# A change to a kernel

A Trainium2 kernel in raw Bass for eight cores. Each change is traced through the code before it is run; then its result is given, and at the end why.

## The inputs

The reference program's inputs, by name, type and shape, before any split over the cores:

~~~text
L0_attn_x: float32 [4, 4096, 1024]
L0_attn_wq: float32 [1024, 1024]
L0_attn_wk: float32 [256, 1024]
L0_attn_wv: float32 [256, 1024]
L0_attn_wo: float32 [1024, 1024]
L0_attn_q_norm_w: float32 [64]
L0_attn_k_norm_w: float32 [64]
L0_ffn_W_r: float32 [1024, 1024]
L0_ffn_W_k: float32 [1024, 1024]
L0_ffn_W_v: float32 [1024, 1024]
L0_ffn_mu_r: float32 [1024]
L0_ffn_mu_k: float32 [1024]
~~~

## The kernel

This version passes the check below. Parts that the changes do not touch are left out, as marked.

~~~python
import numpy as np
import concourse.bass as bass
import concourse.mybir as mybir
from concourse.bass_utils import run_bass_kernel_spmd
F32 = mybir.dt.float32
AF = mybir.ActivationFunctionType
ALU = mybir.AluOpType
AX = mybir.AxisListType
D = 1024
NCH = 8
NH = 16
B, L = 4, 4096
CORE_T = 2048
HALO = 16
TILE = 512
NT = CORE_T // TILE
KW = TILE + HALO
VW = TILE + 32
QB = 32
KB = 48
NPAIR = TILE // (2 * QB)
PAIR0 = [QB * (4 * (p // 2) + p % 2) for p in range(NPAIR)]
NEG = -1e30
NB = 11
SEG = 7
SLOTS = NB * SEG
NRING = 10
J_KV, J_Q, J_K, J_R, J_V, J_O = 0, 1, 3, 5, 7, 9
FIRST = {"xn": 0, "xk": 21, "xr": 35, "ka": 49, "o": 63}
TIDX = {"xn": 0, "xk": 1, "xr": 2, "ka": 3, "o": 4}
SEG_RAW = {0: 0, 2: 1, 5: 3}
SEG_S = {1: 2, 3: 3, 4: 1, 6: 4}
S_SEG = {1: 4, 2: 1, 3: 3, 4: 6}
def seg_at(t, k):
    return k if t > 0 or k not in (1, 2) else 3 - k
def seg_done(o):
    return 3 if o in (1, 2) else o + 1
def _mask(first):
    sl = np.array([2.0 ** (-0.5 * (h + 1)) for h in range(NH)], dtype=np.float64)
    m = np.full((4, QB, 2, 2, 2, KB), NEG, dtype=np.float64)
    for g in range(4):
        for par in range(2):
            for b in range(2):
                for i in range(QB):
                    for sub in range(2):
                        for j in range(i, i + 17):
                            if first and sub == 0 and j < 16:
                                continue
                            m[g, i, par, b, sub, j] = sl[4 * g + 2 * b + par] * (j - i - 16)
    return m.astype(np.float32).reshape(128, 8 * KB)
# ... lines 51 to 55 left out
    blk = np.zeros((128, 128), dtype=np.float32)
# ... lines 57 to 65 left out
def build_program():
    nc = bass.Bass("TRN2", target_bir_lowering=False)
    inp = lambda name, shape: nc.dram_tensor(name, shape, F32, kind="ExternalInput").ap()
    xin = inp("xin", [D, HALO + CORE_T])
    yout = nc.dram_tensor("yout", [D, CORE_T], F32, kind="ExternalOutput").ap()
    w_raw = inp("w_raw", [NB * 4 * 128, 1024])
    w_sum = nc.dram_tensor("w_sum", [NB * 4 * 128, 1024], F32, kind="Internal").ap()
# ... lines 73 to 83 left out
    sb = lambda name, shape: nc.alloc_sbuf_tensor(name, shape, F32).ap()
    pm = lambda name, shape: nc.alloc_psum_tensor(name, shape, F32).ap()
    xbuf = sb("xbuf", [128, NCH * TILE])
    xnbuf = sb("xnbuf", [128, NCH * (TILE + 1)])
    xrbuf = sb("xrbuf", [128, NCH * TILE])
    xkbuf = sb("xkbuf", [128, NCH * TILE])
    qbuf = sb("qbuf", [128, NCH * TILE])
# ... lines 91 to 99 left out
    aux = sb("aux", [128, 1024])
# ... lines 101 to 109 left out
    blk = sb("blk", [128, 128])
# ... lines 111 to 118 left out
    htmp = sb("htmp", [128, HALO])
    khsq = sb("khsq", [128, 2 * HALO])
    psA = pm("psA", [128, 512])
    psB = pm("psB", [128, 512])
    psC = pm("psC", [128, 512])
    psX = pm("psX", [128, 1024])
    psY = pm("psY", [128, 512])
    psZ = pm("psZ", [128, 1024])
    EPS_LN = scal[:, 0:1]
    EPS_RM = scal[:, 1:2]
    chunks = lambda b, w: b.rearrange("p (c t) -> p c t", t=w)
    X3 = chunks(xbuf, TILE)
    XNB = chunks(xnbuf, TILE + 1)
    XN = XNB[:, :, 1:TILE + 1]
    XP = XNB[:, :, 0:TILE]
    KA = XN
    XR3 = chunks(xrbuf, TILE)
    XK3 = chunks(xkbuf, TILE)
    Q4 = qbuf.rearrange("p (b u k v q) -> p b u k v q", b=2, u=2, v=2, q=QB)
    QS = chunks(qbuf, 2 * TILE)
    R3 = chunks(rbuf, TILE)
    K3 = chunks(kbuf, KW)
    VT3 = chunks(vtbuf, VW)
# ... lines 142 to 144 left out
    XH3 = chunks(xhbuf, HALO)
# ... lines 146 to 149 left out
    SRC = {"xn": XN, "xk": XK3, "xr": XR3, "ka": KA}
    BCAST = [psX[:, 0:512], psX[:, 512:1024], psY[:, 0:512], psZ[:, 512:1024]]
    stat = pbuf[0][:, 0:512]
    rows = pbuf[0][:, 0:512]
    def source(j):
        return "xn" if j < J_K else "xk" if j < J_R else "xr" if j < J_V else "ka" if j < J_O else "o"
    def out_view(j, m, n):
        if j == J_KV:
            return (K3, VT3)[m][:, :, HALO + 256 * n: HALO + 256 * n + 256]
        if j < J_K:
            return Q4[:, :, m, 8 * n:8 * n + 8, j - J_Q, :]
        buf = KA if j < J_R else R3
        c = 4 * m + 2 * ((j - 1) % 2)
        return buf[:, c:c + 2, 256 * n: 256 * n + 256]
    def q_chunk(c):
        return Q4[:, c % 2, c // 4, :, c // 2 % 2, :]
    by_block = lambda v: v.rearrange("p (k q) -> p k q", q=QB)
    by_block2 = lambda v: v.rearrange("p c (k q) -> p c k q", q=QB)
    opnd = lambda o: ring[:, 1024 * (o % NRING): 1024 * (o % NRING) + 1024]
# ... lines 169 to 171 left out
    w_count = lambda o: 16 * sum(1 for i in range(o % NRING, o + 1, NRING) if not is_sum0(i))
    st_count = lambda o: 16 * sum(1 for i in range(o % NRING, o + 1, NRING) if is_sum0(i))
    def c11_scalar(t, j):
        return 7 * t + min(j + 1, 7)
    sem = lambda name: nc.semaphore(name).__enter__()
    with nc.Block() as block:
        d_const, d_mask, d_xh, d_y = sem("d_const"), sem("d_mask"), sem("d_xh"), sem("d_y")
# ... lines 179 to 181 left out
        d_aux = sem("d_aux")
        d_w = [sem("d_w%d" % i) for i in range(NRING)]
        d_st = [sem("d_st%d" % i) for i in range(NRING)]
        t_seg, t_stat, t_halo, t_kvh, t_khms = sem("t_seg"), sem("t_stat"), sem("t_halo"), sem("t_kvh"), sem("t_khms")
        t_vtr, t_krms, t_qrms, t_rb = sem("t_vtr"), sem("t_krms"), sem("t_qrms"), sem("t_rb")
        t_qk, t_tr, t_pv = sem("t_qk"), sem("t_tr"), sem("t_pv")
        v_init, v_sum, v_fold, v_var, v_rstd, v_xm, v_xn = (sem("v_init"), sem("v_sum"), sem("v_fold"), sem("v_var"),
                                                           sem("v_rstd"), sem("v_xm"), sem("v_xn"))
        v_hvar, v_xh, v_kh = sem("v_hvar"), sem("v_xh"), sem("v_kh")
        v_xk, v_xr = sem("v_xk"), sem("v_xr")
        v_t = [sem("v_t%d" % (i + 1)) for i in range(4)]
        v_u2, v_c22a, v_c22, v_c21, v_c12, v_c11 = (sem("v_u2"), sem("v_c22a"), sem("v_c22"), sem("v_c21"),
                                                    sem("v_c12"), sem("v_c11"))
# ... lines 195 to 198 left out
        s_kvh, s_khsq, s_khstd = sem("s_kvh"), sem("s_khsq"), sem("s_khstd")
        s_s1, s_c11, s_ka, s_sig = sem("s_s1"), sem("s_c11"), sem("s_ka"), sem("s_sig")
# ... lines 201 to 203 left out
        def sync_program(SY):
# ... lines 205 to 208 left out
            def load(o):
                t, j, s = o // SLOTS, (o % SLOTS) // SEG, o % SEG
                if is_sum0(o):
                    return
                p = o - NRING
                if p >= 0:
                    SY.wait_ge(t_seg, seg_done(p))
                    if p < SLOTS:
                        if p % SEG == 0:
                            SY.wait_ge(v_sum, 4 * (p // SEG) + 3)
                        elif p % SEG in (1, 2):
                            SY.wait_ge(v_sum, 4 * (p // SEG) + 4)
                        if is_sum0(p):
                            SY.wait_ge(d_st[p % NRING], st_count(p))
                if s in SEG_RAW:
                    src = raw_dram(j, SEG_RAW[s])
                else:
                    src = sum_dram(j, SEG_S[s])
                    first = SEG * j + s
                    SY.wait_ge(d_st[first % NRING], st_count(first))
                SY.dma_start(out=opnd(o), in_=src).then_inc(d_w[o % NRING], 16)
            def load_aux(j):
                if j > 0:
                    SY.wait_ge(v_sum, 4 * (j - 1) + 3)
                    SY.wait_ge(t_kvh, 2)
                SY.dma_start(out=aux[:, :], in_=raw_dram(j, 2)).then_inc(d_aux, 16)
            def store_sum(j, i):
                o = SEG * j + S_SEG[i]
                SY.wait_ge(v_sum, 4 * j + i)
                SY.dma_start(out=sum_dram(j, i), in_=opnd(o)).then_inc(d_st[o % NRING], 16)
            def store_y(t, j, m, n):
                c = 4 * m + 2 * (j - J_O)
                if (m, n) == (0, 0):
                    SY.wait_ge(v_c11, 4 * t + j - J_V + 1)
                else:
                    SY.wait_ge(g_stage, 3 * (4 * t + j - J_V) + {(1, 1): 1, (1, 0): 2, (0, 1): 3}[m, n])
                SY.dma_start(out=yout3[:, c:c + 2, TILE * t + 256 * n:TILE * t + 256 * n + 256],
                             in_=R3[:, c:c + 2, 256 * n:256 * n + 256]).then_inc(d_y, 16)
# ... lines 247 to 298 left out
        def tensor_program(T):
            def ln_stat(t):
                T.wait_ge(v_fold, 2 * t + 3)
                T.matmul(psX[:, 0:512], onesd[:, :], XK3[:, 4, :], start=True, stop=True)
                T.wait_ge(v_fold, 2 * t + 4)
                T.matmul(psX[:, 512:1024], onesd[:, :], XK3[:, 0, :], start=True, stop=True).then_inc(t_stat, 1)
            def moving(name, u, n):
                if name == "o":
                    return [Q4[:, c % 2, u, 8 * n:8 * n + 8, c // 2, :] for c in range(4)]
                return [SRC[name][:, 4 * u + c, 256 * n:256 * n + 256] for c in range(4)]
            def segment(t, k):
                j, s = k // SEG, k % SEG
                o, bi = SLOTS * t + k, NB * t + j
                name = source(j)
                ti = 5 * t + TIDX[name]
                if is_sum0(o):
                    T.wait_ge(v_sum, 4 * j + SEG_S[s])
                else:
                    T.wait_ge(d_w[o % NRING], w_count(o))
                if s == 0:
                    bank, mov = A3, moving(name, 0, 0)
                    if name == "xn" and j == J_KV:
                        T.wait_ge(v_xn, 2 * t + 4 if t else 1)
                    elif j == J_K:
                        T.wait_ge(v_xk, 8 * t + 8)
                    elif j == J_R:
                        T.wait_ge(v_xr, 8 * t + 8)
                    elif j == J_V:
                        T.wait_ge(s_ka, 8 * t + 8)
                    elif j == J_O:
                        T.wait_ge(s_o, NPAIR * t + NPAIR)
                    if bi > 0:
                        if 1 <= j <= J_V:
                            T.wait_ge(s_c11, c11_scalar(t, j - 1))
                        else:
                            T.wait_ge(v_c11, 4 * t + max(j - J_V, 0))
                elif s == 1:
                    bank, mov = C3, [T3D[1][:, ch, :] for ch in range(4)]
                    T.wait_ge(v_t[1], ti + 1)
                    T.wait_ge(v_c21, bi)
                elif s == 2:
                    bank, mov = A3, moving(name, 1, 0)
                    T.wait_ge(s_s1, bi + 1)
                    if o == 2:
                        T.wait_ge(v_xn, 2)
                elif s == 3:
                    bank, mov = C3, [T3D[2][:, ch, :] for ch in range(4)]
                    T.wait_ge(v_t[2], ti + 1)
                    T.wait_ge(v_u2, bi + 1)
                elif s == 4:
                    bank, mov = B3, [T3D[0][:, ch, :] for ch in range(4)]
                    T.wait_ge(v_t[0], ti + 1)
                    T.wait_ge(v_c12, bi)
                elif s == 5:
                    bank, mov = C3, [T3D[3][:, ch, :] for ch in range(4)]
                    T.wait_ge(v_t[3], ti + 1)
                    T.wait_ge(v_c22a, bi + 1)
                else:
                    bank, mov = B3, moving(name, 1, 1)
                    T.wait_ge(v_c22, bi + 1)
                w = opnd(o)
                for ch in range(4):
                    for co in range(2):
                        out = by_block(bank[:, co, :]) if name == "o" and s in SEG_RAW else bank[:, co, :]
                        mm = T.matmul(out, w[:, 256 * ch + 128 * co: 256 * ch + 128 * co + 128], mov[ch], start=(s in (0, 1, 4) and ch == 0 and co == 0),
                                      stop=(ch == 3), skip_group_check=True)
                mm.then_inc(t_seg, 1)
            def qk(t, p):
                if p == 0:
# ... lines 368 to 381 left out
            def transposes(t, p):
                T.wait_ge(v_norm, NPAIR * t + p + 1)
                T.wait_ge(s_pt, NPAIR * t + p)
                for kv in range(4):
                    tr = T.transpose(psY[:, 128 * kv:128 * kv + 128], pbuf[p % 2][:, 128 * kv:128 * kv + 128],
                                     ident[:, :])
                tr.then_inc(t_tr, 1)
            def pv(t, p):
                T.wait_ge(s_pt, NPAIR * t + p + 1)
                T.wait_ge(s_o, NPAIR * t + p)
                for b in range(2):
                    for sub in range(2):
                        for par in range(2):
                            out = psZ[64 * par:64 * par + 64, 512 * sub + 128 * b:512 * sub + 128 * b + 128]
                            vc = 256 * p + 128 * b + 64 * par
                            mm = T.matmul(out, vbuf[64 * sub:64 * sub + KB, vc:vc + 64],
                                          ptbuf[64 * sub:64 * sub + KB, 256 * par + 128 * b:256 * par + 128 * b + 128],
                                          start=True, stop=True, tile_position=(64 * sub, 64 * par))
                mm.then_inc(t_pv, 1)
            def rms_rows(ci, a, group, first, last):
                return T.matmul(psZ[32 * group:32 * group + 32, 0:512], sel[:, 32 * a:32 * a + 32], R3[:, ci, :],
                                start=first, stop=last, tile_position=(0, 32 * group), skip_group_check=True)
            def rms_bcast(group, a, out):
                return T.matmul(out, selT[32 * group:32 * group + 32, 128 * a:128 * a + 128],
                                rows[32 * group:32 * group + 32, :], start=True, stop=True,
                                tile_position=(32 * group, 0))
            def kv_halo(m):
                for co in range(2):
                    for ci in range(NCH):
                        w = (opnd(0) if ci < 4 else opnd(2)) if m == 0 else (aux if ci < 4 else opnd(5))
                        cc = 256 * (ci % 4) + 128 * co
                        mm = T.matmul(psZ[:, HALO * (2 * m + co):HALO * (2 * m + co) + HALO], w[:, cc:cc + 128],
                                      XH3[:, ci, :], start=(ci == 0), stop=(ci == NCH - 1))
                mm.then_inc(t_kvh, 1)
            T.wait_ge(v_init, 1)
            T.wait_ge(d_xh, 16)
            T.wait_ge(s_hsq, 1)
            for ci in range(NCH):
                T.matmul(psY[:, 0:HALO], onesd[:, :], XH3[:, ci, :], start=(ci == 0), stop=(ci == NCH - 1))
            for ci in range(NCH):
                mm = T.matmul(psY[:, HALO:2 * HALO], onesd[:, :], XHSQ3[:, ci, :], start=(ci == 0), stop=(ci == NCH - 1))
            mm.then_inc(t_halo, 1)
            for h, (mean, msq) in enumerate(((psX[:, 0:256], psX[:, 512:768]), (psB[:, 0:256], psC[:, 0:256]))):
                if h == 1:
                    T.wait_ge(v_xh, 1)
                    T.wait_ge(d_w[0], w_count(0))
                    T.wait_ge(d_w[2], w_count(2))
                    kv_halo(0)
                T.wait_ge(v_fold, 2 * h + 1)
                T.matmul(mean, onesd[:, :], XK3[:, 4, 256 * h:256 * h + 256], start=True, stop=True)
                T.wait_ge(v_fold, 2 * h + 2)
                T.matmul(msq, onesd[:, :], XK3[:, 0, 256 * h:256 * h + 256], start=True, stop=True).then_inc(t_stat, 1)
            for t in range(NT):
                for k in range(SLOTS):
                    if t == 0 and k == 2:
                        T.wait_ge(d_aux, 16)
                        T.wait_ge(d_w[5], w_count(5))
                        kv_halo(1)
                    if t == 0 and k == 3:
                        T.wait_ge(d_const, 16 * 8)
                        T.wait_ge(s_khsq, 1)
                        T.matmul(psZ[:, 64:96], blk[:, :], khsq[:, :], start=True, stop=True).then_inc(t_khms, 1)
                    if k == 9:
                        T.wait_ge(v_c21, NB * t + 1)
                        T.wait_ge(v_c12, NB * t + 1)
                        if t == 0:
                            T.wait_ge(s_kvh, 2)
                        else:
                            T.wait_ge(v_hcopy, t)
                        T.wait_ge(v_xm, 2 * t + 4)
                        for p in range(NPAIR):
                            for b in range(2):
# ... lines 454 to 478 left out
                    if k == 26:
# ... lines 480 to 482 left out
                        rms_bcast(2, 1, psY[:, 0:512])
                        rms_bcast(3, 1, psZ[:, 512:1024]).then_inc(t_rb, 1)
                    if k == 27:
                        T.wait_ge(v_app, 10 * t + 8)
                        rms_bcast(0, 1, psX[:, 0:512])
                        rms_bcast(1, 1, psX[:, 512:1024]).then_inc(t_rb, 1)
                    if 29 <= k <= 50 and (k - 29) % 3 == 0:
                        qk(t, (k - 29) // 3)
# ... lines 491 to 494 left out
                    if k == 55 and t + 1 < NT:
                        T.wait_ge(v_sub, NPAIR * (t + 1))
                        ln_stat(t + 1)
                    segment(t, seg_at(t, k))
        def vector_program(V):
            def make_sum(j, i):
                o = SEG * j + S_SEG[i]
                p = o - NRING
                if p >= 0:
                    V.wait_ge(t_seg, seg_done(p))
                    if is_sum0(p):
                        V.wait_ge(d_st[p % NRING], st_count(p))
                a11, a12, a22 = SEG * j, SEG * j + 2, SEG * j + 5
                s1, s2 = SEG * j + S_SEG[1], SEG * j + S_SEG[2]
                if i == 1:
                    V.wait_ge(d_aux, 16 * (j + 1))
                    V.wait_ge(d_w[a22 % NRING], w_count(a22))
                    op = V.tensor_tensor(opnd(o), aux[:, :], opnd(a22), op=ALU.add)
                elif i == 2:
                    V.wait_ge(d_w[a11 % NRING], w_count(a11))
                    op = V.tensor_tensor(opnd(o), opnd(s1), opnd(a11), op=ALU.subtract)
                elif i == 3:
                    op = V.tensor_tensor(opnd(o), opnd(a11), aux[:, :], op=ALU.subtract)
                else:
                    V.wait_ge(d_w[a12 % NRING], w_count(a12))
                    op = V.tensor_tensor(opnd(o), opnd(a12), opnd(s2), op=ALU.subtract)
                op.then_inc(v_sum, 1)
            def ln_fold(t, part):
                XKV = xkbuf.rearrange("p (s c t) -> p s c t", s=2, t=TILE)
                if part == 0:
                    V.wait_ge(s_sq, 2 * t + 8)
                    V.tensor_tensor(XK3[:, 0:4, :], XK3[:, 0:4, :], XK3[:, 4:8, :], op=ALU.add)
                elif part == 1:
                    V.tensor_tensor(XK3[:, 4:8, :], X3[:, 0:4, :], X3[:, 4:8, :], op=ALU.add)
                elif part == 2:
                    V.tensor_tensor(XKV[:, :, 0:2, :], XKV[:, :, 0:2, :], XKV[:, :, 2:4, :], op=ALU.add)
                else:
                    V.tensor_tensor(XKV[:, :, 0, :], XKV[:, :, 0, :], XKV[:, :, 1, :], op=ALU.add).then_inc(v_fold, 2)
            def ln_var(t):
                V.wait_ge(s_m2, t + 2)
                V.tensor_tensor(stat, psX[:, 512:1024], stat, op=ALU.subtract).then_inc(v_var, 1)
            def ln_rstd(t):
                V.wait_ge(s_std, t + 2)
                V.reciprocal(stat, stat)
            def ln_center(t, half):
                x = X3[:, 4 * half:4 * half + 4, :]
                V.wait_ge(s_m2, t + 2)
                V.tensor_tensor(x, x, psX[:, 0:512].unsqueeze(1).broadcast_to([128, 4, 512]),
                                op=ALU.subtract).then_inc(v_xm, 1)
            def ln_scale(t, half):
                V.tensor_tensor(XN[:, 4 * half:4 * half + 4, :], X3[:, 4 * half:4 * half + 4, :],
                                stat.unsqueeze(1).broadcast_to([128, 4, 512]), op=ALU.mult).then_inc(v_xn, 1)
            def shift_diff(half):
                c = slice(4 * half, 4 * half + 4)
                V.tensor_tensor(XR3[:, c, :], XN[:, c, :], XP[:, c, :], op=ALU.subtract)
            def mix(dst, mu, c, done):
                V.scalar_tensor_tensor(dst[:, c, :], XR3[:, c, :], mu[:, c:c + 1], XP[:, c, :],
                                       op0=ALU.mult, op1=ALU.add).then_inc(done, 1)
            def make_t_o(t, i):
                V.wait_ge(t_seg, SLOTS * t + FIRST["o"] - (2, 5, 3, 1)[i])
                V.wait_ge(s_o, NPAIR * t + NPAIR)
                for b in range(2):
                    o = lambda u, n: Q4[:, b, u, 8 * n:8 * n + 8, :, :]
                    T = [tbuf[x].rearrange("p (v b k q) -> p b k v q", v=2, b=2, q=QB)[:, b] for x in range(4)]
# ... lines 559 to 567 left out
            def make_t(t, name, i):
                if name == "o":
                    make_t_o(t, i)
                    return
                src = SRC[name]
                f = FIRST[name]
                if t > 0 or name != "xn":
                    V.wait_ge(t_seg, SLOTS * t + f - (2, 5, 3, 1)[i])
                if i == 0:
                    if name == "ka":
                        V.wait_ge(s_ka, 8 * t + 8)
                    op = V.tensor_tensor(T3D[0], src[:, 0:4, 256:512], src[:, 0:4, 0:256], op=ALU.subtract)
                elif i == 1:
                    op = V.tensor_tensor(T3D[1], src[:, 4:8, 256:512], T3D[0], op=ALU.subtract)
                elif i == 2:
                    op = V.tensor_tensor(T3D[2], src[:, 4:8, 256:512], src[:, 0:4, 256:512], op=ALU.subtract)
                else:
                    op = V.tensor_tensor(T3D[3], src[:, 4:8, 0:256], T3D[1], op=ALU.subtract)
                op.then_inc(v_t[i], 1)
            def evacuate(t, k):
                j, s = k // SEG, k % SEG
                shaped = by_block2 if J_Q <= j < J_K else lambda v: v
                bi = NB * t + j
                staged = j >= J_V
                after = 3 * (4 * t + max(j - J_V, 0) - 1) if (j == 0 and t > 0) or j > J_V else None
                if s in (0, 2) and not (s == 2 and staged):
                    return
                V.wait_ge(t_seg, seg_done(SEG * bi + s))
                if s == 1:
                    V.wait_ge(s_s1, bi + 1)
                    if after is not None:
                        V.wait_ge(g_stage, after + 3)
                    V.tensor_tensor(U2V, S1V, C3, op=ALU.add).then_inc(v_u2, 1)
                elif s == 2:
                    dst = out_view(j, 0, 0)
                    if j < J_O:
                        V.wait_ge(s_sig, 6 * t + 6)
                        V.tensor_tensor(dst, A3, dst, op=ALU.mult).then_inc(v_c11, 1)
                    else:
                        V.wait_ge(g_x, 8 * t + 4 * (j - J_O) + 1)
                        V.tensor_tensor(dst, A3, dst, op=ALU.add).then_inc(v_c11, 1)
                elif s == 3:
                    if after is not None:
                        V.wait_ge(g_stage, after + 1)
                    V.tensor_tensor(C22V, S1V, C3, op=ALU.add).then_inc(v_c22a, 1)
                elif s == 4:
                    V.tensor_tensor(C22V if staged else out_view(j, 1, 1), shaped(C22V), shaped(B3),
                                    op=ALU.add).then_inc(v_c22, 1)
                elif s == 5:
                    V.tensor_tensor(S1V if staged else out_view(j, 1, 0), shaped(S1V), shaped(C3),
                                    op=ALU.add).then_inc(v_c21, 1)
                else:
                    V.tensor_tensor(U2V if staged else out_view(j, 0, 1), shaped(U2V), shaped(B3),
                                    op=ALU.add).then_inc(v_c12, 1)
# ... lines 622 to 636 left out
            def softmax_b(t, p):
                P3 = pbuf[p % 2].rearrange("p (s k) -> p s k", k=64)[:, :, 0:KB]
                V.wait_ge(s_exp, NPAIR * t + p + 1)
                V.tensor_reduce(psum_l[:, 0:8], P3, axis=AX.X, op=ALU.add)
                V.drain()
                V.reciprocal(psum_l[:, 8:16], psum_l[:, 0:8])
                V.drain()
                V.tensor_tensor(P3, P3, psum_l[:, 8:16].unsqueeze(-1).broadcast_to([128, 8, KB]),
                                op=ALU.mult).then_inc(v_norm, 1)
# ... lines 646 to 650 left out
            MEAN, MSQ = (psX[:, 0:256], psB[:, 0:256]), (psX[:, 512:768], psC[:, 0:256])
            def add_quarter(h, i):
                tk = slice(256 * h, 256 * h + 256)
                V.wait_ge(d_x0[4 * h + i], 16)
                if i == 1:
                    V.wait_ge(d_x0[4 * h], 16)
                V.tensor_tensor(AX2[:, :, tk], X3[:, 0:2, tk] if i == 1 else AX2[:, :, tk],
                                X3[:, 2 * i:2 * i + 2, tk], op=ALU.add)
                V.wait_ge(s_sq, 4 * h + i + 1)
                V.tensor_tensor(AS2[:, :, tk], XK3[:, 0:2, tk] if i == 1 else AS2[:, :, tk],
                                XK3[:, 2 * i:2 * i + 2, tk], op=ALU.add)
                V.drain()
            def fold_half(h):
                tk = slice(256 * h, 256 * h + 256)
                V.tensor_tensor(XK3[:, 4, tk], AX2[:, 0, tk], AX2[:, 1, tk], op=ALU.add).then_inc(v_fold, 1)
                V.tensor_tensor(XK3[:, 0, tk], AS2[:, 0, tk], AS2[:, 1, tk], op=ALU.add).then_inc(v_fold, 1)
            def var_half(h):
                st = stat[:, 256 * h:256 * h + 256]
                V.wait_ge(s_m2, h + 1)
                V.tensor_tensor(st, MSQ[h], st, op=ALU.subtract).then_inc(v_var, 1)
            def center_piece(h, c):
                x = X3[:, c:c + 4, 256 * h:256 * h + 256]
                V.tensor_tensor(x, x, MEAN[h].unsqueeze(1).broadcast_to([128, 4, 256]),
                                op=ALU.subtract).then_inc(v_xm, 1)
            def rstd_half(h):
                st = stat[:, 256 * h:256 * h + 256]
                V.wait_ge(s_std, h + 1)
                V.reciprocal(st, st)
                V.drain()
            def scale_piece(h, c):
                tk = slice(256 * h, 256 * h + 256)
                V.tensor_tensor(XN[:, c:c + 4, tk], X3[:, c:c + 4, tk],
                                stat[:, tk].unsqueeze(1).broadcast_to([128, 4, 256]), op=ALU.mult).then_inc(v_xn, 1)
            for i in range(1, 4):
                add_quarter(0, i)
            fold_half(0)
            V.wait_ge(s_hm2, 1)
            V.tensor_tensor(htmp[:, :], psY[:, HALO:2 * HALO], htmp[:, :], op=ALU.subtract).then_inc(v_hvar, 1)
            V.tensor_tensor(XH3, XH3, psY[:, 0:HALO].unsqueeze(1).broadcast_to([128, NCH, HALO]), op=ALU.subtract)
            add_quarter(1, 1)
            V.wait_ge(s_hstd, 1)
            V.reciprocal(htmp[:, :], htmp[:, :])
            V.drain()
            V.tensor_tensor(XH3, XH3, htmp[:, :].unsqueeze(1).broadcast_to([128, NCH, HALO]),
                            op=ALU.mult).then_inc(v_xh, 1)
            V.drain()
            V.tensor_copy(XNB[:, :, 0], XH3[:, :, HALO - 1])
            var_half(0)
            center_piece(0, 0)
            add_quarter(1, 2)
            rstd_half(0)
            scale_piece(0, 0)
            center_piece(0, 4)
            add_quarter(1, 3)
            fold_half(1)
            scale_piece(0, 4)
            make_sum(0, 1)
            V.drain()
            make_sum(0, 2)
            var_half(1)
            center_piece(1, 0)
            center_piece(1, 4)
            rstd_half(1)
            scale_piece(1, 0)
            scale_piece(1, 4)
            V.drain()
            make_t(0, "xn", 0)
            V.drain()
            make_t(0, "xn", 1)
            for t in range(NT):
                for k in range(SLOTS):
                    V.drain()
                    if k > 0:
                        evacuate(t, seg_at(t, k - 1))
                    elif t > 0:
                        evacuate(t - 1, SLOTS - 1)
                    if t == 0:
# ... lines 728 to 746 left out
                    if t == 0 and k == 4:
# ... lines 748 to 751 left out
                        V.scalar_tensor_tensor(K3[:, :, 0:HALO], K3[:, :, 0:HALO], knw[:, 0:1], KHSQ3,
                                               op0=ALU.mult, op1=ALU.mult).then_inc(v_kh, 1)
                    if t == 0:
                        if k in (2, 3):
# ... lines 756 to 760 left out
                    elif 1 <= k < 9:
                        mix(XR3, mur, k - 1, v_xr)
                    if k == 20:
                        V.tensor_copy(XNB[:, :, 0], XNB[:, :, TILE])
                    if k == 24:
                        V.wait_ge(s_rrows, t + 1)
                        V.reciprocal(rows, rows).then_inc(v_rrows, 1)
                    if k == 25:
                        V.wait_ge(t_rb, 3 * t + 1)
                        for c in range(2):
                            V.scalar_tensor_tensor(K3[:, c, HALO:KW], K3[:, c, HALO:KW], knw[:, 0:1],
                                                   psX[:, 512 * c:512 * c + 512], op0=ALU.mult,
                                                   op1=ALU.mult).then_inc(v_app, 1)
                        for c in range(2):
                            V.scalar_tensor_tensor(q_chunk(4 + c), q_chunk(4 + c), qnw[:, 0:1],
                                                   by_block(BCAST[2 + c]), op0=ALU.mult,
                                                   op1=ALU.mult).then_inc(v_app, 1)
                    if k == 26:
                        V.wait_ge(t_rb, 3 * t + 2)
# ... lines 780 to 793 left out
                    if t + 1 < NT:
# ... lines 795 to 803 left out
                        if k in (65, 66):
                            if k == 65:
                                V.wait_ge(t_seg, SLOTS * t + 63)
                            ln_scale(t + 1, k - 65)
                        if k in (67, 68):
# ... lines 809 to 814 left out
        def scalar_program(S):
            def evacuate(t, k):
                j, s = k // SEG, k % SEG
                bi = NB * t + j
                if s == 0:
                    S.wait_ge(t_seg, seg_done(SEG * bi))
                    if bi > 0:
                        if j == 0 or j > J_V:
                            S.wait_ge(g_stage, 3 * (4 * t + max(j - J_V, 0) - 1) + 2)
                        else:
                            S.wait_ge(v_c21, bi)
                    S.copy(s1buf[:, :], psA[:, :]).then_inc(s_s1, 1)
                elif s == 2 and j < J_V:
                    S.wait_ge(t_seg, seg_done(SEG * bi + 2))
                    dst = out_view(j, 0, 0)
                    if j < J_K:
                        S.copy(dst, A3 if j == J_KV else by_block2(A3)).then_inc(s_c11, 1)
                    elif j < J_R:
                        S.activation(dst, A3, AF.Relu).then_inc(s_c11, 1)
                        S.drain()
                        S.activation(dst, dst, AF.Square).then_inc(s_ka, 1)
                    else:
                        S.activation(dst, A3, AF.Sigmoid).then_inc(s_c11, 1)
                elif s in (4, 5, 6) and J_K <= j < J_V:
                    done, m, n = {4: (v_c22, 1, 1), 5: (v_c21, 1, 0), 6: (v_c12, 0, 1)}[s]
                    dst = out_view(j, m, n)
                    S.wait_ge(done, bi + 1)
                    if j < J_R:
                        S.activation(dst, dst, AF.Relu)
                        S.drain()
                        S.activation(dst, dst, AF.Square).then_inc(s_ka, 1)
                    else:
                        S.activation(dst, dst, AF.Sigmoid).then_inc(s_sig, 1)
            def ln_square(t, half):
                c = slice(4 * half, 4 * half + 4)
                S.wait_ge(d_x[half], 16 * t)
                S.activation(XK3[:, c, :], X3[:, c, :], AF.Square).then_inc(s_sq, 1)
            def ln_m2(t):
                S.wait_ge(t_stat, t + 2)
                S.activation(stat, psX[:, 0:512], AF.Square).then_inc(s_m2, 1)
            def ln_std(t):
                S.wait_ge(v_var, t + 2)
                S.activation(stat, stat, AF.Sqrt, bias=EPS_LN).then_inc(s_std, 1)
            S.dma_start(out=XH3, in_=xin3[:, :, 0:HALO]).then_inc(d_xh, 16)
            S.dma_start(out=scal[:, :], in_=c_scal[:, :]).then_inc(d_scal, 16)
            def square_quarter(h, i):
                tk = slice(256 * h, 256 * h + 256)
                S.wait_ge(d_x0[4 * h + i], 16)
                S.activation(XK3[:, 2 * i:2 * i + 2, tk], X3[:, 2 * i:2 * i + 2, tk], AF.Square).then_inc(s_sq, 1)
            def m2_half(h, mean):
                S.wait_ge(t_stat, h + 1)
                S.activation(stat[:, 256 * h:256 * h + 256], mean, AF.Square).then_inc(s_m2, 1)
            def std_half(h):
                st = stat[:, 256 * h:256 * h + 256]
                S.wait_ge(v_var, h + 1)
                S.activation(st, st, AF.Sqrt, bias=EPS_LN).then_inc(s_std, 1)
# ... lines 871 to 877 left out
            square_quarter(1, 1)
            S.wait_ge(v_hvar, 1)
            S.wait_ge(d_scal, 16)
            S.activation(htmp[:, :], htmp[:, :], AF.Sqrt, bias=EPS_LN).then_inc(s_hstd, 1)
            m2_half(0, psX[:, 0:256])
            square_quarter(1, 2)
# ... lines 884 to 887 left out
            for t in range(NT):
                for k in range(SLOTS):
                    if k > 0:
                        evacuate(t, seg_at(t, k - 1))
                    if t == 0 and k == 2:
                        S.wait_ge(t_kvh, 2)
                        S.copy(K3[:, :, 0:HALO], psZ[:, 0:32].rearrange("p (c t) -> p c t", t=HALO)).then_inc(s_kvh, 1)
                        S.copy(VT3[:, :, 0:HALO],
                               psZ[:, 32:64].rearrange("p (c t) -> p c t", t=HALO)).then_inc(s_kvh, 1)
                        S.drain()
                        S.activation(KHSQ3, K3[:, :, 0:HALO], AF.Square).then_inc(s_khsq, 1)
                    if t == 0 and k == 3:
                        S.wait_ge(t_khms, 1)
                        S.activation(khsq[:, :], psZ[:, 64:96], AF.Sqrt, bias=EPS_RM).then_inc(s_khstd, 1)
                    if k == 9:
                        S.wait_ge(v_c12, NB * t + 1)
                        S.wait_ge(d_y, 16 * 8 * t)
                        S.drain()
                        S.activation(R3[:, 6:8, :], K3[:, :, HALO:KW], AF.Square).then_inc(s_ksq, 1)
                        S.wait_ge(t_vtr, t + 1)
                        S.copy(vbuf[:, 0:1024], psX[:, :])
                        S.copy(vbuf[:, 1024:2048], psZ[:, :]).then_inc(s_v, 1)
                    if k in (15, 21):
                        S.drain()
                    if k == 15:
                        S.wait_ge(v_c12, NB * t + 2)
                        S.activation(by_block2(R3[:, 0:2, :]), Q4[:, :, 0, :, 0, :], AF.Square).then_inc(s_qsq, 1)
                        S.activation(by_block2(R3[:, 4:6, :]), Q4[:, :, 1, :, 0, :], AF.Square).then_inc(s_qsq, 1)
                    if k == 21:
                        S.wait_ge(t_krms, t + 1)
                        S.wait_ge(v_c21, NB * t + 3)
                        S.activation(by_block2(R3[:, 6:8, :]), Q4[:, :, 1, :, 1, :], AF.Square).then_inc(s_qsq, 1)
                        S.wait_ge(v_c12, NB * t + 3)
# ... lines 921 to 979 left out
_NC_CACHE = [None]
def _operands(wt, cols):
    out = []
    for m in range(2):
        for kh in range(2):
            w = wt[512 * kh:512 * kh + 512, cols[m]:cols[m] + 256]
            out.append(w.reshape(4, 128, 256).transpose(1, 0, 2).reshape(128, 1024))
    return out
def kernel(L0_attn_x, L0_attn_wq, L0_attn_wk, L0_attn_wv, L0_attn_wo,
# ... lines 989 to 999 left out
    qnw = f32c(np.tile(np.asarray(L0_attn_q_norm_w), 2)[:, None])
    knw = f32c(np.tile(np.asarray(L0_attn_k_norm_w), 2)[:, None])
    mur = f32c(np.asarray(L0_ffn_mu_r).reshape(NCH, 128).T)
    muk = f32c(np.asarray(L0_ffn_mu_k).reshape(NCH, 128).T)
    scal = f32c(np.tile(np.array([1e-5, 0.01], dtype=np.float32), (128, 1)))
# ... lines 1005 to 1031 left out
~~~

## The check

Each version is built for the chip and then run in the instruction-level simulator with its race detector on. The run must end, and the outputs must be finite and agree with the reference within bounds. A version can fail by a data race, a semaphore race, a deadlock, NaN or inf, wrong values, a read of memory that it has not written, or a refusal by the build. The simulator fills memory that was never written with NaN and refuses most reads of bytes that still belong to an earlier tile.

## Change 1, to the kernel above

~~~diff
--- before.py
+++ after.py
@@ -29,12 +29,13 @@
 FIRST = {"xn": 0, "xk": 21, "xr": 35, "ka": 49, "o": 63}
 TIDX = {"xn": 0, "xk": 1, "xr": 2, "ka": 3, "o": 4}
 SEG_RAW = {0: 0, 2: 1, 5: 3}
+SEG_OF = {0: 0, 1: 2, 3: 5}
 SEG_S = {1: 2, 3: 3, 4: 1, 6: 4}
 S_SEG = {1: 4, 2: 1, 3: 3, 4: 6}
-def seg_at(t, k):
-    return k if t > 0 or k not in (1, 2) else 3 - k
+DIRECT = [(0, 0), (2, 0), (1, 1), (3, 1), (2, 0), (0, 0), (3, 1), (1, 1)]
+HW = HALO + TILE // 2
 def seg_done(o):
-    return 3 if o in (1, 2) else o + 1
+    return {0: 5, 2: 7, 5: 6}.get(o, 0) if o < SEG else o + 1
 def _mask(first):
     sl = np.array([2.0 ** (-0.5 * (h + 1)) for h in range(NH)], dtype=np.float64)
     m = np.full((4, QB, 2, 2, 2, KB), NEG, dtype=np.float64)
@@ -84,7 +85,7 @@
     sb = lambda name, shape: nc.alloc_sbuf_tensor(name, shape, F32).ap()
     pm = lambda name, shape: nc.alloc_psum_tensor(name, shape, F32).ap()
     xbuf = sb("xbuf", [128, NCH * TILE])
-    xnbuf = sb("xnbuf", [128, NCH * (TILE + 1)])
+    xnbuf = sb("xnbuf", [128, NCH * KW])
     xrbuf = sb("xrbuf", [128, NCH * TILE])
     xkbuf = sb("xkbuf", [128, NCH * TILE])
     qbuf = sb("qbuf", [128, NCH * TILE])
@@ -128,9 +129,9 @@
     EPS_RM = scal[:, 1:2]
     chunks = lambda b, w: b.rearrange("p (c t) -> p c t", t=w)
     X3 = chunks(xbuf, TILE)
-    XNB = chunks(xnbuf, TILE + 1)
-    XN = XNB[:, :, 1:TILE + 1]
-    XP = XNB[:, :, 0:TILE]
+    XNB = chunks(xnbuf, KW)
+    XN = XNB[:, :, HALO:KW]
+    XP = XNB[:, :, HALO - 1:KW - 1]
     KA = XN
     XR3 = chunks(xrbuf, TILE)
     XK3 = chunks(xkbuf, TILE)
@@ -182,12 +183,12 @@
         d_aux = sem("d_aux")
         d_w = [sem("d_w%d" % i) for i in range(NRING)]
         d_st = [sem("d_st%d" % i) for i in range(NRING)]
-        t_seg, t_stat, t_halo, t_kvh, t_khms = sem("t_seg"), sem("t_stat"), sem("t_halo"), sem("t_kvh"), sem("t_khms")
+        t_seg, t_stat, t_halo, t_khms = sem("t_seg"), sem("t_stat"), sem("t_halo"), sem("t_khms")
         t_vtr, t_krms, t_qrms, t_rb = sem("t_vtr"), sem("t_krms"), sem("t_qrms"), sem("t_rb")
         t_qk, t_tr, t_pv = sem("t_qk"), sem("t_tr"), sem("t_pv")
         v_init, v_sum, v_fold, v_var, v_rstd, v_xm, v_xn = (sem("v_init"), sem("v_sum"), sem("v_fold"), sem("v_var"),
                                                            sem("v_rstd"), sem("v_xm"), sem("v_xn"))
-        v_hvar, v_xh, v_kh = sem("v_hvar"), sem("v_xh"), sem("v_kh")
+        v_hvar, v_kh = sem("v_hvar"), sem("v_kh")
         v_xk, v_xr = sem("v_xk"), sem("v_xr")
         v_t = [sem("v_t%d" % (i + 1)) for i in range(4)]
         v_u2, v_c22a, v_c22, v_c21, v_c12, v_c11 = (sem("v_u2"), sem("v_c22a"), sem("v_c22"), sem("v_c21"),
@@ -212,7 +213,8 @@
                     return
                 p = o - NRING
                 if p >= 0:
-                    SY.wait_ge(t_seg, seg_done(p))
+                    if seg_done(p) > 0:
+                        SY.wait_ge(t_seg, seg_done(p))
                     if p < SLOTS:
                         if p % SEG == 0:
                             SY.wait_ge(v_sum, 4 * (p // SEG) + 3)
@@ -230,7 +232,7 @@
             def load_aux(j):
                 if j > 0:
                     SY.wait_ge(v_sum, 4 * (j - 1) + 3)
-                    SY.wait_ge(t_kvh, 2)
+                    SY.wait_ge(t_seg, 4)
                 SY.dma_start(out=aux[:, :], in_=raw_dram(j, 2)).then_inc(d_aux, 16)
             def store_sum(j, i):
                 o = SEG * j + S_SEG[i]
@@ -318,7 +320,7 @@
                 if s == 0:
                     bank, mov = A3, moving(name, 0, 0)
                     if name == "xn" and j == J_KV:
-                        T.wait_ge(v_xn, 2 * t + 4 if t else 1)
+                        T.wait_ge(v_xn, 2 * t + 4)
                     elif j == J_K:
                         T.wait_ge(v_xk, 8 * t + 8)
                     elif j == J_R:
@@ -338,13 +340,11 @@
                     T.wait_ge(v_c21, bi)
                 elif s == 2:
                     bank, mov = A3, moving(name, 1, 0)
-                    T.wait_ge(s_s1, bi + 1)
-                    if o == 2:
-                        T.wait_ge(v_xn, 2)
+                    T.wait_ge(s_s1, bi)
                 elif s == 3:
                     bank, mov = C3, [T3D[2][:, ch, :] for ch in range(4)]
                     T.wait_ge(v_t[2], ti + 1)
-                    T.wait_ge(v_u2, bi + 1)
+                    T.wait_ge(v_u2, bi)
                 elif s == 4:
                     bank, mov = B3, [T3D[0][:, ch, :] for ch in range(4)]
                     T.wait_ge(v_t[0], ti + 1)
@@ -352,7 +352,7 @@
                 elif s == 5:
                     bank, mov = C3, [T3D[3][:, ch, :] for ch in range(4)]
                     T.wait_ge(v_t[3], ti + 1)
-                    T.wait_ge(v_c22a, bi + 1)
+                    T.wait_ge(v_c22a, bi)
                 else:
                     bank, mov = B3, moving(name, 1, 1)
                     T.wait_ge(v_c22, bi + 1)
@@ -405,14 +405,32 @@
                 return T.matmul(out, selT[32 * group:32 * group + 32, 128 * a:128 * a + 128],
                                 rows[32 * group:32 * group + 32, :], start=True, stop=True,
                                 tile_position=(32 * group, 0))
-            def kv_halo(m):
-                for co in range(2):
-                    for ci in range(NCH):
-                        w = (opnd(0) if ci < 4 else opnd(2)) if m == 0 else (aux if ci < 4 else opnd(5))
-                        cc = 256 * (ci % 4) + 128 * co
-                        mm = T.matmul(psZ[:, HALO * (2 * m + co):HALO * (2 * m + co) + HALO], w[:, cc:cc + 128],
-                                      XH3[:, ci, :], start=(ci == 0), stop=(ci == NCH - 1))
-                mm.then_inc(t_kvh, 1)
+            def direct(i):
+                quad, kh = DIRECT[i]
+                half = i // 4
+                T.wait_ge(v_xn, 2 * half + kh + 1)
+                if quad == 2:
+                    T.wait_ge(d_aux, 16)
+                    w = aux
+                else:
+                    T.wait_ge(d_w[SEG_OF[quad]], w_count(SEG_OF[quad]))
+                    w = opnd(SEG_OF[quad])
+                kv = quad // 2
+                for ch in range(4):
+                    c = 4 * kh + ch
+                    for co in range(2):
+                        if half == 0:
+                            out = (psZ[:, 512 * co:512 * co + HW] if kv == 0 else (psA, psY)[co][:, 0:HW])
+                            mov = XNB[:, c, 0:HW]
+                        else:
+                            col = 512 * kv + 256 * co
+                            out = psX[:, col:col + 256]
+                            mov = XNB[:, c, HW:KW]
+                        first = i in (0, 1, 4, 5) and ch == 0 and (half == 0 or co == 0)
+                        mm = T.matmul(out, w[:, 256 * ch + 128 * co:256 * ch + 128 * co + 128], mov,
+                                      start=first, stop=(i in (2, 3, 6, 7) and ch == 3), skip_group_check=True)
+                if i > 0:
+                    mm.then_inc(t_seg, 1)
             T.wait_ge(v_init, 1)
             T.wait_ge(d_xh, 16)
             T.wait_ge(s_hsq, 1)
@@ -423,24 +441,23 @@
             mm.then_inc(t_halo, 1)
             for h, (mean, msq) in enumerate(((psX[:, 0:256], psX[:, 512:768]), (psB[:, 0:256], psC[:, 0:256]))):
                 if h == 1:
-                    T.wait_ge(v_xh, 1)
-                    T.wait_ge(d_w[0], w_count(0))
-                    T.wait_ge(d_w[2], w_count(2))
-                    kv_halo(0)
+                    direct(0)
                 T.wait_ge(v_fold, 2 * h + 1)
                 T.matmul(mean, onesd[:, :], XK3[:, 4, 256 * h:256 * h + 256], start=True, stop=True)
                 T.wait_ge(v_fold, 2 * h + 2)
                 T.matmul(msq, onesd[:, :], XK3[:, 0, 256 * h:256 * h + 256], start=True, stop=True).then_inc(t_stat, 1)
+            for i in range(1, 4):
+                direct(i)
+            T.wait_ge(v_xm, 2)
+            T.wait_ge(v_var, 1)
+            direct(4)
+            T.wait_ge(d_const, 16 * 8)
+            T.wait_ge(s_khsq, 1)
+            T.matmul(psZ[:, 64:96], blk[:, :], khsq[:, :], start=True, stop=True).then_inc(t_khms, 1)
+            for i in range(5, 8):
+                direct(i)
             for t in range(NT):
                 for k in range(SLOTS):
-                    if t == 0 and k == 2:
-                        T.wait_ge(d_aux, 16)
-                        T.wait_ge(d_w[5], w_count(5))
-                        kv_halo(1)
-                    if t == 0 and k == 3:
-                        T.wait_ge(d_const, 16 * 8)
-                        T.wait_ge(s_khsq, 1)
-                        T.matmul(psZ[:, 64:96], blk[:, :], khsq[:, :], start=True, stop=True).then_inc(t_khms, 1)
                     if k == 9:
                         T.wait_ge(v_c21, NB * t + 1)
                         T.wait_ge(v_c12, NB * t + 1)
@@ -495,13 +512,15 @@
                     if k == 55 and t + 1 < NT:
                         T.wait_ge(v_sub, NPAIR * (t + 1))
                         ln_stat(t + 1)
-                    segment(t, seg_at(t, k))
+                    if t > 0 or k >= SEG:
+                        segment(t, k)
         def vector_program(V):
             def make_sum(j, i):
                 o = SEG * j + S_SEG[i]
                 p = o - NRING
                 if p >= 0:
-                    V.wait_ge(t_seg, seg_done(p))
+                    if seg_done(p) > 0:
+                        V.wait_ge(t_seg, seg_done(p))
                     if is_sum0(p):
                         V.wait_ge(d_st[p % NRING], st_count(p))
                 a11, a12, a22 = SEG * j, SEG * j + 2, SEG * j + 5
@@ -590,11 +609,19 @@
                 bi = NB * t + j
                 staged = j >= J_V
                 after = 3 * (4 * t + max(j - J_V, 0) - 1) if (j == 0 and t > 0) or j > J_V else None
+                if bi == 0:
+                    if s == 6:
+                        V.wait_ge(t_seg, 6)
+                        V.tensor_copy(VT3[:, 0, HW:KW], psX[:, 512:768]).then_inc(v_c21, 1)
+                        V.tensor_copy(VT3[:, 1, HW:KW], psX[:, 768:1024]).then_inc(v_c12, 1)
+                        V.wait_ge(t_seg, 7)
+                        V.tensor_copy(K3[:, :, HW:KW], psX[:, 0:512].rearrange("p (c t) -> p c t", c=2)).then_inc(v_c22, 1)
+                    return
                 if s in (0, 2) and not (s == 2 and staged):
                     return
                 V.wait_ge(t_seg, seg_done(SEG * bi + s))
                 if s == 1:
-                    V.wait_ge(s_s1, bi + 1)
+                    V.wait_ge(s_s1, bi)
                     if after is not None:
                         V.wait_ge(g_stage, after + 3)
                     V.tensor_tensor(U2V, S1V, C3, op=ALU.add).then_inc(v_u2, 1)
@@ -691,29 +718,28 @@
             V.wait_ge(s_hstd, 1)
             V.reciprocal(htmp[:, :], htmp[:, :])
             V.drain()
-            V.tensor_tensor(XH3, XH3, htmp[:, :].unsqueeze(1).broadcast_to([128, NCH, HALO]),
-                            op=ALU.mult).then_inc(v_xh, 1)
-            V.drain()
-            V.tensor_copy(XNB[:, :, 0], XH3[:, :, HALO - 1])
+            V.tensor_tensor(XNB[:, :, 0:HALO], XH3, htmp[:, :].unsqueeze(1).broadcast_to([128, NCH, HALO]),
+                            op=ALU.mult)
             var_half(0)
             center_piece(0, 0)
-            add_quarter(1, 2)
             rstd_half(0)
             scale_piece(0, 0)
             center_piece(0, 4)
+            V.drain()
+            scale_piece(0, 4)
+            add_quarter(1, 2)
             add_quarter(1, 3)
             fold_half(1)
-            scale_piece(0, 4)
+            var_half(1)
+            center_piece(1, 0)
+            rstd_half(1)
+            scale_piece(1, 0)
+            center_piece(1, 4)
+            V.drain()
+            scale_piece(1, 4)
             make_sum(0, 1)
             V.drain()
             make_sum(0, 2)
-            var_half(1)
-            center_piece(1, 0)
-            center_piece(1, 4)
-            rstd_half(1)
-            scale_piece(1, 0)
-            scale_piece(1, 4)
-            V.drain()
             make_t(0, "xn", 0)
             V.drain()
             make_t(0, "xn", 1)
@@ -721,7 +747,7 @@
                 for k in range(SLOTS):
                     V.drain()
                     if k > 0:
-                        evacuate(t, seg_at(t, k - 1))
+                        evacuate(t, k - 1)
                     elif t > 0:
                         evacuate(t - 1, SLOTS - 1)
                     if t == 0:
@@ -761,7 +787,7 @@
                     elif 1 <= k < 9:
                         mix(XR3, mur, k - 1, v_xr)
                     if k == 20:
-                        V.tensor_copy(XNB[:, :, 0], XNB[:, :, TILE])
+                        V.tensor_copy(XNB[:, :, HALO - 1], XNB[:, :, KW - 1])
                     if k == 24:
                         V.wait_ge(s_rrows, t + 1)
                         V.reciprocal(rows, rows).then_inc(v_rrows, 1)
@@ -816,6 +842,8 @@
             def evacuate(t, k):
                 j, s = k // SEG, k % SEG
                 bi = NB * t + j
+                if bi == 0:
+                    return
                 if s == 0:
                     S.wait_ge(t_seg, seg_done(SEG * bi))
                     if bi > 0:
@@ -888,12 +916,13 @@
             for t in range(NT):
                 for k in range(SLOTS):
                     if k > 0:
-                        evacuate(t, seg_at(t, k - 1))
+                        evacuate(t, k - 1)
                     if t == 0 and k == 2:
-                        S.wait_ge(t_kvh, 2)
-                        S.copy(K3[:, :, 0:HALO], psZ[:, 0:32].rearrange("p (c t) -> p c t", t=HALO)).then_inc(s_kvh, 1)
-                        S.copy(VT3[:, :, 0:HALO],
-                               psZ[:, 32:64].rearrange("p (c t) -> p c t", t=HALO)).then_inc(s_kvh, 1)
+                        S.wait_ge(t_seg, 2)
+                        S.copy(K3[:, :, 0:HW], psZ.rearrange("p (c t) -> p c t", c=2)[:, :, 0:HW]).then_inc(s_kvh, 1)
+                        S.wait_ge(t_seg, 3)
+                        S.copy(VT3[:, 0, 0:HW], psA[:, 0:HW]).then_inc(s_c11, 1)
+                        S.copy(VT3[:, 1, 0:HW], psY[:, 0:HW]).then_inc(s_kvh, 1)
                         S.drain()
                         S.activation(KHSQ3, K3[:, :, 0:HALO], AF.Square).then_inc(s_khsq, 1)
                     if t == 0 and k == 3:
~~~

### Trace

1. Hunks in order.
- Constants: `SEG_OF`, `DIRECT` and `HW` = 16 + 256 = 272 are added; `seg_at` goes; `seg_done` gives 5, 7, 6 for slots 0, 2, 5 and 0 for slots 1, 3, 4, 6.
- `xnbuf` grows to 8 × 528 columns, with `XN` and `XP` shifted.
- `t_kvh` and `v_xh` go.
- Sync: the t_seg wait is skipped at zero; `load_aux` waits t_seg 4.
- Tensor: waits on `s_s1`, `v_u2` and `v_c22a` drop by one; `kv_halo` becomes `direct(i)` on psZ, psA, psY, psX; t=0 segments 0 to 6 go.
- Vector: bi 0 is evacuated by three copies out of psX; the prologue is reordered.
- Scalar: bi 0 is skipped in `evacuate`; the k == 2 copies read psZ, psA, psY.

2. Growth of `xnbuf` is 8 × 15 × 4 = 480 bytes per partition, which is small. `XN` is columns 16 to 527 and `XP` 15 to 526. The k == 20 copy of column 527 to column 15 is the same carry as before.

3. Do the t_seg numbers name the last reader of each weight? Increments come from i = 1..7. Slot 0 is read at i = 0 and 5 (count 5), slot 2 at i = 2 and 7 (count 7), slot 5 at i = 3 and 6 (count 6), and aux at i = 1 and 4 (count 4). These match `seg_done` and `load_aux`. The first ordinary segment, 7, brings t_seg to 8 = `seg_done(7)`. The numbering holds.

4. Can a sum slot be reused early, now that slots 1, 3, 4 and 6 have no t_seg wait? `make_sum(1,1)` writes opnd(11), slot 1, after `d_st`; the reader `make_sum(0,4)` is on the same Vector queue, with the `V.drain()` at the top of each k between them. Slot 4 is read by `make_sum(0,2)`, while a load of o = 14 waits only for d_st of slot 4. `load(12)` waits v_sum 4, which covers that read if it precedes on Sync; the issue order is in left-out lines.

5. Moved Vector prologue. `center_piece(0,0)`, then `rstd_half(0)` with its drain, then `scale_piece(0,0)`: read after write is drained. `center_piece(0,4)` and `center_piece(1,4)` are each followed by `V.drain()`. The halo write to `XNB[:, :, 0:HALO]` lies before the drain in `rstd_half(0)`, and `direct(0)` waits v_xn 1, so the halo is there when read. For a cycle: `direct(0)` needs v_xn 1, which needs s_std 1 and no half 1 statistics, so the chain runs. `d_const` and the buffers behind AX2 and AS2 are in left-out lines.

6. PSUM in the direct phase. i = 0 starts psZ columns 0:272 and 512:784, two banks; i = 2 accumulates. i = 1 starts psA and psY; i = 3 accumulates. psY's halo statistics were read by Vector before v_xn 1. i = 4 writes psX[:, 512:768] with start and psX[:, 768:1024] without: same 2 KiB bank. The Trainium skill's PSUM page says a start clears the written bits of the whole bank, so co = 1 overwrites first and i = 6 adds. i = 5 does the same for columns 0:512. The earlier readers of psX are closed by `T.wait_ge(v_xm, 2)` and `T.wait_ge(v_var, 1)`; Scalar's mean read precedes v_var through s_m2. The khms matmul into psZ waits s_khsq 1, after Scalar's copy of psZ.

7. Shifted counts. With bi 0 skipped, s_s1, v_u2 and v_c22a first rise at bi = 1, and their waits there are 1: matched. s_c11 rises once at k == 2, and segment 7 waits `c11_scalar(0,0)` = 1, which follows the psA read. s_kvh reaches 2. v_c21, v_c12 and v_c22 each rise once.

8. What do those three now mean? Vector at k = 7, t = 0:
`V.tensor_copy(VT3[:, 0, HW:KW], psX[:, 512:768]).then_inc(v_c21, 1)`
`V.tensor_copy(VT3[:, 1, HW:KW], psX[:, 768:1024]).then_inc(v_c12, 1)`
`V.wait_ge(t_seg, 7)`
`V.tensor_copy(K3[:, :, HW:KW], ...).then_inc(v_c22, 1)`.
Before, segment 6 was the K quarter (0, 1) and signalled v_c12, the last of the three. Now v_c12 comes before the K copy starts, and only v_c22 covers it.

9. Who reads K3 columns 272:528 on v_c12? Scalar at k == 9 runs `S.wait_ge(v_c12, NB * t + 1)`, which is 1, `d_y` at 0, its own drain, and then `S.activation(R3[:, 6:8, :], K3[:, :, HALO:KW], AF.Square)`. Could an earlier Scalar wait cover v_c22? Evacuations 0 to 6 return at once. `evacuate(0, 7)` waits t_seg 8 and v_c21 1. t_seg 8 comes from segment 7, whose waits are a weight load and s_c11 1; it says nothing of Vector's K copy. `evacuate(0, 8)` has no branch. No printed edge leads from v_c22 to this read. Scalar's read and Vector's write of K3 are unordered.

10. Who overwrites psX? Tensor at k == 9, t = 0 waits v_c21 1, v_c12 1, s_kvh 2 and v_xm 4, then writes the V transposes; Scalar afterwards copies `psX[:, :]` as their result, so bank 0 of psX is written. Vector's K copy reads `psX[:, 0:512]`, that bank. Segments 7 and 8 add v_t[1] 1 and v_c21 1, both signalled earlier. The first wait on v_c22 that needs bi = 1 is segment 13. So Tensor may write the bank under Vector's read; the PSUM page says such engines in one bank and quadrant collide. The transposes' own lines are left out, so a wait inside them is unseen.

11. For later t, bi > 0 keeps the old order (s = 4, 5, 6), with K's last quarter on v_c12, so the flaw is confined to t = 0.

12. Weighing: the direct sums, weight reuse and shifted counts agree. The K copy is signalled by v_c22 alone, after v_c12, while Scalar's square of K3 and Tensor's psX transposes wait only on v_c12 and v_c21. Values may well come out right by timing, yet nothing printed orders the accesses, and a race detector is expected to report this first, on K3 or on psX bank 0.

Verdict before the run: it fails with a data race (chance of passing: 7 in 100).

### Result

The version failed with a data race.

~~~text
PsumBankConflict: PSUM bank conflict (core 0): PE WRITE(psX) and the earlier DVE READ(psX) both use PSUM bank 3, partitions 0-31, and nothing orders them: the earlier instruction is DVE instruction #56 and engine PE is only synchronized with DVE instructions through #55.
Prior Instruction I-5656 : DVE TensorCopy out=[dt.float32@kbuf_set+272:[[1056, 128], [528, 2], [1, 256]]] in=[dt.float32@psX_set:[[1024, 128], [1, 512]]]  update:S[v_c22]++1
Current Instruction I-1106 :  PE Matmult out=[dt.float32@psX_set:[[1024, 128], [1, 128]]] in=[dt.float32@ident_set:[[128, 128], [1, 128]], dt.float32@vtbuf_set:[[1088, 128], [1, 128]]] start_tensor_calc=True stop_tensor_calc=True is_transpose=True tile_size=(128, 128) tile_position=(0, 0) 
~~~

## Trying a fix

Steps 8 to 10 found it: DVE #56 is the K copy behind v_c22, and PE, synchronized through #55, writes psX unordered. Moving v_c12 onto that last copy orders PE and also Scalar's square of K3; v_c22 goes to the second VT3 copy.

~~~diff
--- before.py
+++ after.py
@@ -614,7 +614,7 @@
                         V.wait_ge(t_seg, 6)
                         V.tensor_copy(VT3[:, 0, HW:KW], psX[:, 512:768]).then_inc(v_c21, 1)
-                        V.tensor_copy(VT3[:, 1, HW:KW], psX[:, 768:1024]).then_inc(v_c12, 1)
+                        V.tensor_copy(VT3[:, 1, HW:KW], psX[:, 768:1024]).then_inc(v_c22, 1)
                         V.wait_ge(t_seg, 7)
-                        V.tensor_copy(K3[:, :, HW:KW], psX[:, 0:512].rearrange("p (c t) -> p c t", c=2)).then_inc(v_c22, 1)
+                        V.tensor_copy(K3[:, :, HW:KW], psX[:, 0:512].rearrange("p (c t) -> p c t", c=2)).then_inc(v_c12, 1)
                     return
                 if s in (0, 2) and not (s == 2 and staged):
~~~

Tensor and Scalar both wait for v_c12 1 at k == 9, now signalled by the last of three copies, so the psX read and K3 write precede them. Each counter still gains one. No cycle appears: the K copy needs only t_seg 7. The second VT3 copy is covered through Vector's order, as the message's count through #55 suggests. The remaining risk is a fault in left-out lines or among the moved prologue buffers that this race hid. Chance of passing: 82 in 100.

The patched version passed the check.

The run confirms that the bank conflict is gone and that nothing behind it fails the check; the patched version was not run on a chip. The patch cures the fault: v_c12 is again last. The order added is Tensor's and Scalar's wait for the K copy, which both need, so nothing of the change is given up. The Scalar side was never run alone, so that half is not proven separately.

## Why change 1 failed

A count raised by a compute instruction covers the compute work in front of it on its queue, not a copy issued after it, and two engines on one PSUM bank and quadrant must be ordered. The first half shows in the message's count through #55, the second in its first line and the PSUM page of the Trainium skill.

Before the change segments 4, 5 and 6 signalled v_c22, v_c21 and v_c12 in that order, and those evacuations read B3 and C3, not psX. By that page an overlap on a chip raises `PSUM_COLLISION` and mostly corrupts the read, so a chip is exposed too; not run.

The trace in hindsight. The forecast was right, by the true cause. Step 8 found the turn, and step 10 followed it to psX, the pair in the message.

Step 10's list of waits is short. Segment 8 takes a sum slot, so by `T.wait_ge(v_sum, 4 * j + SEG_S[s])` it also waits for v_sum 6, and where Vector makes that sum is in left-out lines. A sum made after the K copy would have ordered Tensor; the message shows that it does not. Segment 13, which step 10 names, runs `T.wait_ge(v_c22, bi + 1)`, which with bi = 1 asks for 2; being later than k == 9, it could not help.

The result settles the doubt of step 10: no left-out wait in front of the reported transpose orders it after the K copy. Step 9's race on K3 was not reported and was not run as a failure of its own; the patched version closes it as well, since Scalar's `S.wait_ge(v_c12, NB * t + 1)` now counts the K copy. Step 4 rested partly on Sync's left-out issue order; the patched version does not alter that.

To carry over. When a change reorders several evacuations that signal different semaphores, check each consumer that waited for only the formerly last count, both for the data written and for the PSUM bank read.
